# A change to a kernel

A Trainium2 kernel in raw Bass. Each change is traced through the code before it is run; then its result is given, and at the end why.

## The inputs

From the reference program:

~~~python
kernel_name = 'mk_dlrm_tower_d1_rec_r8_28bdd8'
~~~

The reference program's inputs, by name, type and shape:

~~~text
r_dense_t: float32 [512, 256]
ids: int32 [512, 26]
tbl_0: float32 [1250, 64]
tbl_1: float32 [12500, 64]
tbl_2: float32 [12500, 64]
tbl_3: float32 [1250, 64]
tbl_4: float32 [12500, 64]
tbl_5: float32 [1250, 64]
tbl_6: float32 [1250, 64]
tbl_7: float32 [1000, 64]
tbl_8: float32 [1250, 64]
tbl_9: float32 [1250, 64]
tbl_10: float32 [1000, 64]
tbl_11: float32 [1250, 64]
tbl_12: float32 [1250, 64]
tbl_13: float32 [1000, 64]
tbl_14: float32 [1000, 64]
tbl_15: float32 [125000, 64]
tbl_16: float32 [125000, 64]
tbl_17: float32 [1000, 64]
tbl_18: float32 [12500, 64]
tbl_19: float32 [1250, 64]
tbl_20: float32 [1250, 64]
tbl_21: float32 [1000, 64]
tbl_22: float32 [125000, 64]
tbl_23: float32 [12500, 64]
tbl_24: float32 [12500, 64]
tbl_25: float32 [1000, 64]
W_top1: float32 [768, 512]
b_top1: float32 [512]
W_top2: float32 [512, 256]
b_top2: float32 [256]
W_top3: float32 [256, 1]
L0_rec_Wd: float32 [128, 256]
L0_rec_gd: float32 [128]
L0_rec_bd: float32 [128]
L0_rec_Ws: float32 [128, 64]
L0_rec_gs: float32 [128]
L0_rec_bs: float32 [128]
L0_rec_Wsi: float32 [32, 26]
L0_rec_gsi: float32 [32]
L0_rec_bsi: float32 [32]
L0_rec_Wl: float32 [512, 528]
L0_rec_gl: float32 [512]
L0_rec_bl: float32 [512]
~~~

## The kernel

This version passes the check below. Parts that the changes do not touch are left out, as marked.

~~~python
from contextlib import ExitStack
import numpy as np
import concourse.bass as bass
from concourse import mybir
ALU = mybir.AluOpType
ACT = mybir.ActivationFunctionType
AX_X = mybir.AxisListType.X
F32 = mybir.dt.float32
BF16 = mybir.dt.bfloat16
I32 = mybir.dt.int32
P = 128
EPS = 1e-5
B = 512
NF = 26
D = 64
E = 128
PR = 32
DENSE = 256
OUT = 512
KEPT = 384
H1 = 512
H2 = 256
GROUP = 128
NG = B // GROUP
TILES = GROUP * NF // P
PAIRS = TILES // 2
HALF = TILES // 2
QS = 16
QUARTERS = GROUP // QS
BLOCKS = QUARTERS // 2
QUAD = 4 * D
ITEMS = 2 * PR + 3
SLOTS = QS // 4
NB = GROUP // 4
KC = PR // 8
ROW_ONE, ROW_S, ROW_XS = 32, 64, 96
ROWS_X = ROW_XS + 1
def span(k):
    return P * k // NF, (P * k + P - 1) // NF
SPANS = [span(k)[1] - span(k)[0] + 1 for k in range(HALF)]
AT = [sum(SPANS[:k]) for k in range(HALF)]
NSPAN = sum(SPANS)
def pieces(k):
    lo, hi = span(k)
    out = []
    for c in range(BLOCKS):
        a, b = max(lo, QS * c), min(hi, QS * c + QS - 1)
        if a <= b:
            out.append((c, (a - QS * c) * PR, (b - a + 1) * PR, (AT[k] + a - lo) * PR))
    return out
LAST_PAIR = [(QS * NF * (c + 1) - 1) // P for c in range(BLOCKS)]
FIRST_PAIR = [QS * NF * c // P for c in range(BLOCKS)]
STEPS = NG * PAIRS
QUADS = STEPS // 2
QUADS_AHEAD = 3
PROJECT_LAG, NORM_LAG, GRAM_LAG = 1, 2, 3
def due(step, lag):
    g, j = divmod(step - lag, PAIRS)
    return [BLOCKS * g + c for c in range(BLOCKS) if LAST_PAIR[c] == j and 0 <= g < NG]
def gram_entry(p, k):
    i, c = p % PR, KC * (p // PR) + k
    return None if i == c else (i, c) if i > c else (PR - 1 - i, PR - 1 - c)
STACKING = 16 * 4 * 4
ACT_PARTS = [(1, 1), (1, 2), (1, 3), (3, 2), (3, 3)]
POOL_PARTS = [(2, 0), (2, 1), (2, 2), (2, 3)]
DVE_PARTS = [(a, r) for a in range(4) for r in range(4) if (a, r) not in ACT_PARTS + POOL_PARTS]
EARLY = NB // 2
NTU, NPC = 2, 2
def wait_if_any(eng, semaphore, value):
    if value > 0:
        eng.wait_ge(semaphore, value)
def dlrm_tower(nc, t):
    ctx = ExitStack()
    with ctx:
        def sb(name, shape, dt=F32):
            return ctx.enter_context(nc.sbuf_tensor(name, shape, dt))
        def pb(name, shape):
            return ctx.enter_context(nc.psum_tensor(name, shape, F32))
        def sem(name):
            return ctx.enter_context(nc.semaphore(name))
# ... lines 81 to 95 left out
        T = sb("T", [P, GROUP // 2, ITEMS])
        gram = sb("gram", [P, 2, ITEMS, NB])
        z = [sb(f"z{i}", [P, 2, 4, KC, NB]) for i in range(2)]
        zm = [sb(f"zm{i}", [P, KC, 4, NB]) for i in range(2)]
        zx = [sb(f"zx{i}", [P, 4, NB]) for i in range(2)]
        f_bn = sb("f_bn", [P, 6])
        f_mv = sb("f_mv", [P, 2])
# ... lines 103 to 161 left out
        TU = [pb(f"tu{i}", [P, 512]) for i in range(NTU)]
        PC = [pb(f"pc{i}", [P, QS, PR]) for i in range(NPC)]
        PY = [pb(f"py{i}", [P, QS, PR]) for i in range(2)]
        PZ = pb("pz", [P, 512])
        PZv = PZ[:, 0:SLOTS * ITEMS].rearrange("p (b c) -> p c b", c=ITEMS)
        PF = pb("pf", [P, 512])
# ... lines 168 to 179 left out
        v_done = sem("v_done")
# ... lines 181 to 183 left out
        f_done = sem("f_done")
# ... lines 185 to 194 left out
        embT_ready = sem("embT_ready")
        wc_ready = sem("wc_ready")
        mbd_ready = sem("mbd_ready")
        u_sd_ready = sem("u_sd_ready")
        cs_ready = sem("cs_ready")
        ysq_ready = sem("ysq_ready")
        y_sd_ready = sem("y_sd_ready")
        xcol_ready = sem("xcol_ready")
        gram_ready = sem("gram_ready")
        f_sd_ready = sem("f_sd_ready")
        zT_ready = sem("zT_ready")
# ... lines 206 to 224 left out
        wg_ready = sem("wg_ready")
        multiplied = sem("multiplied")
        u_sum_ready = sem("u_sum_ready")
        u_ms_ready = sem("u_ms_ready")
# ... lines 229 to 231 left out
        y_r_ready = sem("y_r_ready")
        T_ready = sem("T_ready")
        f_bn_ready = sem("f_bn_ready")
        f_mv_ready = sem("f_mv_ready")
        f_r_ready = sem("f_r_ready")
        znorm_ready = sem("znorm_ready")
        stacked = [sem(f"stacked{i}") for i in range(2)]
        late_stacked = sem("late_stacked")
        linear_ready = sem("linear_ready")
        turned = sem("turned")
        merged = sem("merged")
        stored = sem("stored")
        def f_bank(g):
            return PF if g < NG - 1 else PY[0][:, :, :].rearrange("p b c -> p (b c)")
        def folded(g, a, r, columns):
            at = PR * (a % 2) + KC * r
            of = gram[PR * a:PR * a + PR, g % 2, at:at + KC, columns]
            row, k, column = of.ap
            return bass.AP(of.tensor, of.offset, [row, (NB * (PR - KC - 2 * KC * r), 2), k, column])
        def layer1(g, m):
            return PF[:, P * m:P * m + P] if g < NG - 1 else [*TU, *(c[:, :, :].rearrange("p b c -> p (b c)") for c in PC)][m][:, 0:P]
        def layer2(g, m):
            return PF[:, P * m:P * m + P] if g < NG - 1 else [PF, PZ][m][:, 0:P]
        def layer3(g):
            return PF[0:1, 0:GROUP] if g < NG - 1 else TU[0][0:1, 0:GROUP]
        block = ctx.enter_context(nc.Block())
        @block.sync
        def _(sp):
            sp.dma_start(index_parts[:, :], t["index_parts"]).then_inc(l_ids, 16)
            sp.dma_start(proj_w[:, :], t["proj_w"]).then_inc(l_proj, 16)
            sp.dma_start(bias9[:, 0:E], t["bs"].partition_broadcast(P)).then_inc(l_nine, 16)
            sp.dma_start(sel9[:, :, :], t["sel9"]).then_inc(l_nine, 16)
            sp.wait_ge(gathered[0], 32)
            for dst, src in ((wl, "wl"), (wlx, "wlx"), (gb, "gb"), (sel, "sel"), (gbsi, "gbsi"), (mask, "mask"),
                             (glbl, "glbl"), (w1, "w1"), (b1, "b1"), (w2, "w2"), (b2, "b2"), (w3, "w3")):
                sp.dma_start(dst[tuple(slice(None) for _ in dst.shape)], t[src]).then_inc(l_late, 16)
            def stack(g, samples):
                sp.wait_ge(gram_ready, g * QUARTERS + samples.stop // SLOTS)
                wait_if_any(sp, f_done, g - 1)
                for a in range(4):
                    for r in range(4):
                        sp.dma_start(z[g % 2][PR * r:PR * r + PR, :, a, :, samples], folded(g, a, r, samples)).then_inc(stacked[g % 2], 16)
            for g in range(NG - 1):
                stack(g, slice(0, NB))
            sp.wait_ge(y_ready, NG)
            sp.dma_start(t["out"].rearrange("b one -> one b"), y_row[:, :]).then_inc(stored, 16)
            sp.wait_ge(stored, 16)
        @block.gpsimd
        def _(pool):
            pool.memset(eps[:, :], EPS).then_inc(consts_ready, 1)
# ... lines 282 to 284 left out
            def gather(pairs):
                for pair in pairs:
                    g, j = divmod(pair, PAIRS)
                    if pair % 2 == 0:
                        wait_if_any(pool, t_done, pair // 2 + 1 - QUADS_AHEAD)
                    for half in range(2):
                        pool.indirect_dma_start(
                            emb[:, 2 * pair + half, :], None, t["tables"],
                            bass.IndirectOffsetOnAxis(ap=rows_at[:, 2 * g + half, j:j + 1], axis=0),
                        ).then_inc(gathered[pair], 16)
# ... lines 295 to 305 left out
            for i in range(2):
                pool.memset(zx[i][ROW_ONE:ROW_ONE + 1, :, :], 1.0).then_inc(consts_ready, 1)
            gather(range(6, STEPS))
            last = NG - 1
            pool.wait_ge(gram_ready, NG * QUARTERS - QUARTERS // 2)
            pool.wait_ge(f_done, last - 1)
            for a in range(4):
                for r in range(4):
                    pool.tensor_copy(z[last % 2][PR * r:PR * r + PR, :, a, :, 0:EARLY], folded(last, a, r, slice(0, EARLY)))
            pool.wait_ge(gram_ready, NG * QUARTERS)
            for a, r in POOL_PARTS:
                i = pool.tensor_copy(z[last % 2][PR * r:PR * r + PR, :, a, :, EARLY:], folded(last, a, r, slice(EARLY, NB)))
            i.then_inc(late_stacked, 1)
        @block.tensor
        def _(pe):
            def transposes(i):
                for half in range(2):
                    pe.wait_ge(gathered[2 * i + half], 32)
                    if half == 0:
                        wait_if_any(pe, multiplied, i + 1 - NTU)
                    mm = pe.transpose(TU[i % NTU][:, P * half:P * half + P],
                                      emb[:, 4 * i + 2 * half:4 * i + 2 * half + 2, :].rearrange("p t d -> p (t d)"), ident)
                mm.then_inc(t_done, 1)
            def spread_products(i):
                pe.wait_ge(embT_ready, i + 1)
                for half in range(2):
                    mm = pe.matmul(TU[i % NTU][:, QUAD + P * half:QUAD + P * half + P],
                                   embT[:, i % 2, P * half:P * half + P], mbd[:, :], start=True, stop=True)
                mm.then_inc(v_done, 1)
            def combine(g, j):
                pe.wait_ge(scaled, (g * PAIRS + j) // 2 + 1)
                if g == 0:
                    pe.wait_ge(wbd_ready, j + 1)
                of = emb[:, 2 * (g * PAIRS + j):2 * (g * PAIRS + j) + 2, :].rearrange("p t d -> p (t d)")
                for c, col, n, at in pieces(j):
                    m = BLOCKS * g + c
                    first = j == FIRST_PAIR[c]
                    if first:
                        wait_if_any(pe, cs_ready, m + 1 - NPC)
                    mm = pe.matmul(PC[m % NPC][:, :, :].rearrange("p b c -> p (b c)")[:, col:col + n], of,
                                   wbd[:, :, :].rearrange("p b c -> p (b c)")[:, at:at + n],
                                   start=first, stop=col + n == QS * PR, skip_group_check=True)
                    if j == LAST_PAIR[c]:
                        mm.then_inc(c_done, 1)
            def project(m):
                pe.wait_ge(cs_ready, m + 1)
                wait_if_any(pe, T_ready, 2 * m)
                if m == 0:
                    pe.wait_ge(bias_ready, 1)
                    pe.wait_ge(wg_ready, 1)
                for half in range(2):
                    at = slice(D * half, D * half + D)
                    pe.matmul(PY[half][:, :, :].rearrange("p b c -> p (b c)"), bias_l[at, :],
                              bias_r[at, :, :].rearrange("p b c -> p (b c)"),
                              start=True, stop=False, skip_group_check=True)
                for half in range(2):
                    at = slice(D * half, D * half + D)
                    mm = pe.matmul(PY[half][:, :, :].rearrange("p b c -> p (b c)"), wg[at, :],
                                   cs[at, m % 2, :, :].rearrange("p b c -> p (b c)"),
                                   start=False, stop=True, skip_group_check=True)
                mm.then_inc(y_done, 1)
            def gram_products(m, half):
                pe.wait_ge(T_ready, 2 * m + half + 1)
                if m % BLOCKS == 0 and half == 0:
                    pe.wait_ge(xcol_ready, m // BLOCKS + 1)
                wait_if_any(pe, gram_ready, 2 * m + half)
                at = QS // 2 * (2 * (m % BLOCKS) + half)
                for b in range(SLOTS):
                    for h in range(2):
                        of = T[:, at + 2 * b + h, :]
                        mm = pe.matmul(PZ[2 * PR * h:2 * PR * h + 2 * PR, ITEMS * b:ITEMS * (b + 1)],
                                       of[:, 0:2 * PR], of, start=True, stop=True)
                mm.then_inc(z_done, 1)
            def flat_layer(g, chunks):
                for k in chunks:
                    if k == 0:
                        pe.wait_ge(merged, g + 1)
                        pe.wait_ge(zx_xs_ready, g + 1)
                        if g < NG - 1:
                            wait_if_any(pe, y_ready, g)
                        if g == 0:
                            pe.wait_ge(wl5_ready, 1)
                            pe.wait_ge(wl_ready, KC)
                    if k < KC:
                        mm = pe.matmul(f_bank(g)[:, :], zm[g % 2][:, k, :, :].rearrange("p a b -> p (a b)"), wl[:, k, :],
                                       start=(k == 0), stop=False)
                    else:
                        pe.wait_ge(linear_ready, g + 1)
                        pe.matmul(f_bank(g)[:, :], zx[g % 2][0:ROWS_X, :, :].rearrange("p a b -> p (a b)"), wl5[0:ROWS_X, :],
                                  start=False, stop=True).then_inc(f_done, 1)
            def z_transposes(g):
                pe.wait_ge(znorm_ready, g + 1)
                for c in range(KEPT // P):
                    mm = pe.transpose(f_bank(g)[:, P * c:P * c + P], znorm[:, P * c:P * c + P], ident)
                mm.then_inc(tz_done, 1)
            def mlp1(g, columns, chunks=(3, 4, 0, 1, 2)):
                if 0 in chunks:
                    pe.wait_ge(zT_ready, g + 1)
                for m in columns:
                    for c in chunks:
                        rhs = zT[:, c, :] if c < 3 else denseT[:, c - 3, GROUP * g:GROUP * (g + 1)]
                        mm = pe.matmul(layer1(g, m), w1[:, c, P * m:P * m + P], rhs,
                                       start=(c == 3), stop=(c == 2))
                    if chunks[-1] == 2:
                        mm.then_inc(m1_done, 1)
            def mlp2(g):
                if g < NG - 1:
                    pe.wait_ge(h1_ready, (g + 1) * (H1 // P))
                    for m in range(H2 // P):
                        for c in range(H1 // P):
                            mm = pe.matmul(layer2(g, m), w2[:, c, P * m:P * m + P], h1[:, c, :],
                                           start=(c == 0), stop=(c == H1 // P - 1))
                else:
                    pe.wait_ge(y_ready, g)
                    for c in range(H1 // P):
                        pe.wait_ge(h1_ready, g * (H1 // P) + c + 1)
                        for m in range(H2 // P):
                            mm = pe.matmul(layer2(g, m), w2[:, c, P * m:P * m + P], h1[:, c, :],
                                           start=(c == 0), stop=(c == H1 // P - 1))
                mm.then_inc(m2_done, 1)
            def mlp3(g):
                pe.wait_ge(h2_ready, g + 1)
                for c in range(H2 // P):
                    mm = pe.matmul(layer3(g), w3[:, c:c + 1], h2[:, c, :],
                                   start=(c == 0), stop=(c == H2 // P - 1))
                mm.then_inc(m3_done, 1)
            def last_layers(g, since):
                if since == 9:
                    flat_layer(g, (0, 1))
                if since == 10:
                    flat_layer(g, (2, 3))
                if since == 11:
                    flat_layer(g, (4,))
                if since == 14:
                    z_transposes(g)
                if since == 15:
                    mlp1(g, (0, 1))
                if since == 16:
                    mlp1(g, (2, 3))
                if since == 18:
                    mlp2(g)
                if since == 20:
                    mlp3(g)
            def bias_sums():
                pe.wait_ge(wsi_ready, 1)
                pe.matmul(PZ[:, 0:PR], ones[0:NF, :], wsi_rows[0:NF, 0, :], start=True, stop=True).then_inc(sc_done, 1)
            def spread_matrix():
                pe.wait_ge(wsT_ready, 1)
                pe.transpose(TU[1][:, 0:P], wsT, ident).then_inc(wc_done, 1)
                pe.wait_ge(wc_ready, 1)
                pe.matmul(TU[1][:, P:2 * P], wc[:, :], wc[:, :], start=True, stop=True).then_inc(m_done, 1)
            def x_projected():
                pe.wait_ge(wd_ready, 1)
                pe.wait_ge(l_dense, 32)
                for g in range(NG):
                    for c in range(DENSE // P):
                        mm = pe.matmul(PF[:, E * g:E * g + E], denseT[:, c, GROUP * g:GROUP * (g + 1)], wdT[:, c, :],
                                       start=(c == 0), stop=(c == DENSE // P - 1))
                mm.then_inc(x_done, 1)
            def x_transposes():
                pe.wait_ge(x_rows_ready, 1)
                for g in range(NG):
                    mm = pe.transpose(PF[:, GROUP * g:GROUP * (g + 1)], x_rows[:, g, :], ident)
                mm.then_inc(xt_done, 1)
            def x_sums():
                pe.wait_ge(xT_ready, 1)
                pe.matmul(PF[0:1, :], ones[:, 0:1], xT[:, :], start=True, stop=True).then_inc(xs_done, 1)
            def folded_weights():
                pe.wait_ge(fold_ready, 1)
                pe.wait_ge(xs_ready, 1)
                for k in range(KC):
                    pe.matmul(PF[0:ROWS_X, :], fold[:, k, :], wl[:, k, :], start=(k == 0), stop=False)
                pe.matmul(PF[0:ROWS_X, :], foldx[:, :], wlx[:, :], start=False, stop=True).then_inc(w5_done, 1)
            pe.wait_ge(consts_ready, 2)
            pe.wait_ge(l_proj, 16)
            spread_matrix()
            bias_sums()
            x_projected()
            transposes(0)
            pe.wait_ge(mbd_ready, 1)
            spread_products(0)
            for step in range(STEPS):
                g, j = divmod(step, PAIRS)
                i = step // 2 + 1
                if step % 2 == 0 and i < QUADS:
                    transposes(i)
                combine(g, j)
                if step % 2 == 0 and i < QUADS:
                    spread_products(i)
                if step == 0:
                    x_transposes()
                if step == 3:
                    x_sums()
                if step == 8:
                    folded_weights()
                for m in due(step, PROJECT_LAG):
                    project(m)
                for m in due(step, GRAM_LAG):
                    gram_products(m, 0)
                for m in due(step, GRAM_LAG + 1):
                    gram_products(m, 1)
                for group in range(g):
                    last_layers(group, step - PAIRS * (group + 1))
            last = NG - 1
            end = BLOCKS * NG - 1
            gram_products(end - 1, 1)
            project(end)
            z_transposes(last - 1)
            mlp1(last, (0, 1, 2, 3), (3, 4))
            gram_products(end, 0)
            gram_products(end, 1)
            mlp1(last - 1, (0, 1, 2, 3))
            flat_layer(last, (0, 1, 2, 3, 4))
            mlp2(last - 1)
            mlp3(last - 1)
            z_transposes(last)
            mlp1(last, (0, 1, 2, 3), (0, 1, 2))
            mlp2(last)
            mlp3(last)
        @block.scalar
        def _(act):
# ... lines 527 to 529 left out
            def spread_matrix():
                act.wait_ge(wc_done, 1)
                act.activation(wc[:, :], TU[1][:, 0:P], ACT.Copy, scale=float(E) ** -0.5).then_inc(wc_ready, 1)
                act.wait_ge(m_done, 1)
                act.wait_ge(consts_ready, 3)
                act.activation(mbd[0:D, 0:D], TU[1][0:D, P:P + D], ACT.Copy)
                act.activation(mbd[D:P, D:P], TU[1][D:P, P + D:2 * P], ACT.Copy).then_inc(mbd_ready, 1)
            def embT_copy(i):
                act.wait_ge(t_done, i + 1)
                act.activation(embT[:, i % 2, :], TU[i % NTU][:, 0:QUAD], ACT.Copy).then_inc(embT_ready, 1)
            def u_spread(i):
                act.wait_ge(u_ms_ready, i + 1)
                act.activation(u_sd[:, i % 2, :], u_ms[:, i % 2, :], ACT.Sqrt).then_inc(u_sd_ready, 1)
            def c_copy(m):
                act.wait_ge(c_done, m + 1)
                wait_if_any(act, y_done, m - 1)
                act.activation(cs[:, m % 2, :, :], PC[m % NPC][:, :, :], ACT.Copy).then_inc(cs_ready, 1)
            def y_square(m):
                act.wait_ge(y_done, m + 1)
                for half in range(2):
                    act.activation(ysq[:, half, :, :], PY[half][:, :, :], ACT.Square,
                                   scale=float(PR) ** -0.5).then_inc(ysq_ready, 1)
            def y_spread(m):
                act.wait_ge(y_ms_ready, 2 * m + 2)
                act.activation(y_sd[:, m % 2, :, :], y_ms[:, m % 2, :, :], ACT.Sqrt, bias=eps[:, :]).then_inc(y_sd_ready, 1)
            def gram_copy(m, half):
                g, q = m // BLOCKS, 2 * (m % BLOCKS) + half
                act.wait_ge(z_done, 2 * m + half + 1)
                wait_if_any(act, stacked[g % 2], STACKING * (g // 2))
                act.activation(gram[:, g % 2, :, SLOTS * q:SLOTS * (q + 1)], PZv,
                               ACT.Copy).then_inc(gram_ready, 1)
            def x_columns(g):
                wait_if_any(act, z_done, g * QUARTERS)
                act.activation(T[:, :, 2 * PR:2 * PR + 2].rearrange("p (b h) s -> p b h s", h=2),
                               xT[:, GROUP * g:GROUP * (g + 1)].rearrange("p (h s b) -> p b h s", h=2, s=2), ACT.Copy).then_inc(xcol_ready, 1)
            def x_sums_copy(g):
                wait_if_any(act, f_done, g - 1)
                act.activation(zx[g % 2][ROW_XS:ROW_XS + 1, :, :].rearrange("p a b -> p (a b)"),
                               xs[ROW_XS:ROW_XS + 1, g, :, :].rearrange("p a b -> p (a b)"),
                               ACT.Copy).then_inc(zx_xs_ready, 1)
            def f_spread(g):
                act.wait_ge(f_mv_ready, g + 1)
                act.activation(f_sd[:, :], f_mv[:, 1:2], ACT.Sqrt, bias=eps[:, :]).then_inc(f_sd_ready, 1)
            def z_scaled(g):
                act.wait_ge(tz_done, g + 1)
                for c in range(KEPT // P):
                    a = act.activation(zT[:, c, :], f_bank(g)[:, P * c:P * c + P], ACT.Identity, scale=glbl[:, 0, c:c + 1], bias=glbl[:, 1, c:c + 1])
                a.then_inc(zT_ready, 1)
            def h1_relu(g):
                if g < NG - 1:
                    act.wait_ge(m1_done, (g + 1) * (H1 // P))
                for m in range(H1 // P):
                    if g == NG - 1:
                        act.wait_ge(m1_done, g * (H1 // P) + m + 1)
                    act.activation(h1[:, m, :], layer1(g, m), ACT.Relu, bias=b1[:, m:m + 1]).then_inc(h1_ready, 1)
            def h2_relu(g):
                act.wait_ge(m2_done, g + 1)
                for m in range(H2 // P):
                    a = act.activation(h2[:, m, :], layer2(g, m), ACT.Relu, bias=b2[:, m:m + 1])
                a.then_inc(h2_ready, 1)
            def y_copy(g):
                act.wait_ge(m3_done, g + 1)
                act.activation(y_row[0:1, GROUP * g:GROUP * (g + 1)], layer3(g),
                               ACT.Copy).then_inc(y_ready, 1)
            def last_layers(g, since):
                if since == 3:
                    x_sums_copy(g)
                if since == 12:
                    f_spread(g)
                if since == 14:
                    z_scaled(g)
                if since == 16:
                    h1_relu(g)
                if since == 19:
                    h2_relu(g)
                if since == 21:
                    y_copy(g)
            def late_stack(g, samples):
                for a, r in ACT_PARTS:
                    i = act.activation(z[g % 2][PR * r:PR * r + PR, :, a, :, samples], folded(g, a, r, samples), ACT.Copy)
                i.then_inc(late_stacked, 1)
            def x_spread():
                act.wait_ge(x_done, 1)
                for g in range(NG):
                    a = act.activation(xsq[:, g, :], PF[:, E * g:E * g + E], ACT.Square, scale=float(E) ** -0.5,
                                       accum_out=x_ms[:, g:g + 1])
                a.then_inc(x_ms_ready, 1)
                act.wait_ge(x_ms_ready, 1)
                act.activation(x_sd[:, :], x_ms[:, :], ACT.Sqrt, bias=eps[:, :]).then_inc(x_sd_ready, 1)
            def x_scaled():
                act.wait_ge(xt_done, 1)
                act.activation(xT[:, :], PF[:, :], ACT.Identity, scale=gdbd[:, 0:1],
                               bias=gdbd[:, 1:2]).then_inc(xT_ready, 1)
            act.wait_ge(consts_ready, 2)
            act.activation(warm[:, :], eps[:, :], ACT.Sqrt)
            spread_matrix()
            act.wait_ge(l_comb, 16)
            x_spread()
            embT_copy(0)
            u_spread(0)
            for step in range(STEPS):
                g, j = divmod(step, PAIRS)
                i = step // 2 + 1
                if step == 12:
                    act.wait_ge(l_late, 16 * 12)
                    act.wait_ge(consts_ready, 10)
                if step % 2 == 0 and i < QUADS:
                    embT_copy(i)
                for m in due(step, NORM_LAG):
                    y_spread(m)
                for m in due(step, 0):
                    c_copy(m)
                if step % 2 == 0 and i < QUADS:
                    u_spread(i)
                if step == 1:
                    x_scaled()
                if j == 4:
                    x_columns(g)
                if step == 4:
                    act.wait_ge(xs_done, 1)
                    act.activation(xs[ROW_XS:ROW_XS + 1, :, :, :].rearrange("p g a b -> p (g a b)"), PF[0:1, :],
                                   ACT.Copy).then_inc(xs_ready, 1)
                if step == 10:
                    act.wait_ge(w5_done, 1)
                    act.activation(wl5[0:ROWS_X, :], PF[0:ROWS_X, :], ACT.Copy).then_inc(wl5_ready, 1)
                for m in due(step, PROJECT_LAG):
                    y_square(m)
                for m in due(step, GRAM_LAG):
                    gram_copy(m, 0)
                for m in due(step, GRAM_LAG + 1):
                    gram_copy(m, 1)
                for group in range(g):
                    last_layers(group, step - PAIRS * (group + 1))
            last = NG - 1
            end = BLOCKS * NG - 1
            gram_copy(end - 1, 1)
            y_square(end)
            y_spread(end)
            z_scaled(last - 1)
            gram_copy(end, 0)
            gram_copy(end, 1)
            act.wait_ge(gram_ready, NG * QUARTERS)
            late_stack(last, slice(EARLY, NB))
            x_sums_copy(last)
            h1_relu(last - 1)
            f_spread(last)
            h2_relu(last - 1)
            z_scaled(last)
            y_copy(last - 1)
            h1_relu(last)
            h2_relu(last)
            y_copy(last)
        @block.vector
        def _(dve):
            steps = [0]
# ... lines 685 to 688 left out
            def centre(w, m, n):
                chain(dve.tensor_reduce(m, w, AX_X, ALU.add))
                chain(dve.tensor_scalar(m, m, -1.0 / n, None, ALU.mult))
                bc = m.unsqueeze(2).to_broadcast([*w.shape]) if len(w.shape) == 3 else m.to_broadcast([*w.shape])
                return dve.tensor_tensor(w, w, bc, ALU.add)
            def bias_parts():
                dve.wait_ge(l_nine, 32)
                dve.wait_ge(sc_done, 1)
                chain(dve.tensor_copy(bias9[:, E:], PZ[:, 0:PR]))
                chain(dve.tensor_copy(part[:, 0, :], bias9[:, :]))
                chain(dve.tensor_tensor(rest[:, 0, :], bias9[:, :], part[:, 0, :], ALU.subtract))
                chain(dve.tensor_copy(part[:, 1, :], rest[:, 0, :]))
                chain(dve.tensor_tensor(rest[:, 1, :], rest[:, 0, :], part[:, 1, :], ALU.subtract))
                chain(dve.tensor_copy(part[:, 2, :], rest[:, 1, :]))
                chain(dve.tensor_tensor(chosen[:, :, :], part[:, :, :], sel9[:, :, :], ALU.mult))
                chain(dve.tensor_reduce(acc9[:, :], chosen[:, :, :].rearrange("p i w -> p w i"), AX_X, ALU.add))
                chain(dve.tensor_copy(bias_l[:, :], acc9[:, 0:E]))
                dve.tensor_copy(bias_r[:, :, :], acc9[:, E:].unsqueeze(1).to_broadcast([P, QS, PR])).then_inc(bias_ready, 1)
            def place(k):
                n = SPANS[k]
                dve.tensor_tensor(wbd[:, AT[k]:AT[k] + n, :], wsi_rows[:, k, :].unsqueeze(1).to_broadcast([P, n, PR]),
                                  in_span[:, AT[k]:AT[k] + n].unsqueeze(2).to_broadcast([P, n, PR]),
                                  ALU.mult).then_inc(wbd_ready, 1)
            def x_normalised():
                dve.wait_ge(x_sd_ready, 1)
                dve.reciprocal(x_r[:, :], x_sd[:, :]).then_inc(x_r_ready, 1)
                dve.wait_ge(x_r_ready, 1)
                dve.tensor_tensor(x_rows[:, :, :], PF[:, :].rearrange("p (g e) -> p g e", e=E),
                                  x_r[:, :].unsqueeze(2).to_broadcast([P, NG, E]), ALU.mult).then_inc(x_rows_ready, 1)
            def fold_weights():
                dve.wait_ge(l_late, 16 * 12)
                dve.wait_ge(consts_ready, 10)
                ga, gB, ba, bB = (gb[:, i, :] for i in range(4))
                chain(dve.tensor_tensor(gg[:, 0, :], ga, gB, ALU.mult))
                chain(dve.tensor_tensor(gg[:, 1, :], ga, bB, ALU.mult))
                chain(dve.tensor_tensor(gg[:, 2, :], gB, ba, ALU.mult))
                chain(dve.tensor_tensor(gg[:, 3, :], ba, bB, ALU.mult))
                chain(dve.tensor_tensor(fold_b[:, :, :], sel[:, 1, :, :],
                                        gg[:, 2, :].unsqueeze(2).to_broadcast([P, KC, PR]), ALU.mult))
                to = fold[:, :, ROW_S:ROW_S + PR]
                chain(dve.tensor_tensor(to, sel[:, 0, :, :], gg[:, 1, :].unsqueeze(2).to_broadcast([P, KC, PR]), ALU.mult))
                chain(dve.tensor_tensor(to, to, fold_b[:, :, :], ALU.add))
                chain(dve.tensor_scalar(fold[:, :, ROW_ONE:ROW_ONE + 1], gg[:, 3, :].unsqueeze(2), float(E), None,
                                        ALU.mult))
                chain(dve.tensor_scalar(foldx[:, 0:PR], ident[0:PR, 0:PR], gbsi[:, 0:1], None, ALU.mult))
                dve.tensor_copy(foldx[:, ROW_XS:ROW_XS + 1], gbsi[:, 1:2]).then_inc(fold_ready, 1)
            def scale_wl(k):
                dve.wait_ge(w5_done, 1)
                dve.tensor_scalar(wl[:, k, :], wl[:, k, :], gg[:, 0, k:k + 1], None, ALU.mult).then_inc(wl_ready, 1)
            def gamma_weights():
                dve.tensor_tensor(wg[:, :], wsT, gs_b, ALU.mult).then_inc(wg_ready, 1)
            def u_sums(i):
                dve.wait_ge(v_done, i + 1)
                dve.tensor_tensor(prod[:, i % 2, :], TU[i % NTU][:, QUAD:2 * QUAD],
                                  emb[:, 4 * i:4 * i + 4, :].rearrange("p t d -> p (t d)"), ALU.mult).then_inc(multiplied, 1)
                dve.wait_ge(multiplied, i + 1)
                dve.tensor_reduce(u_sum[:, i % 2, :], prod[:, i % 2, :].rearrange("p (t d) -> p t d", d=D), AX_X,
                                  ALU.add).then_inc(u_sum_ready, 1)
                dve.wait_ge(u_sum_ready, i + 1)
                dve.tensor_scalar(u_ms[:, i % 2, :], u_sum[:, i % 2, :], 0.0, EPS, ALU.max, ALU.add).then_inc(u_ms_ready, 1)
            def scale_rows(i):
                dve.wait_ge(u_sd_ready, i + 1)
                dve.reciprocal(u_r[:, i % 2, :], u_sd[:, i % 2, :]).then_inc(u_r_ready, 1)
                dve.wait_ge(u_r_ready, i + 1)
                rows = emb[:, 4 * i:4 * i + 4, :]
                dve.tensor_tensor(rows, rows, u_r[:, i % 2, :].unsqueeze(2).to_broadcast([P, 4, D]),
                                  ALU.mult).then_inc(scaled, 1)
            def y_sums(m):
                for half in range(2):
                    dve.wait_ge(ysq_ready, 2 * m + half + 1)
                    dve.tensor_reduce(y_ms[:, m % 2, half, :], ysq[:, half, :, :], AX_X, ALU.add).then_inc(y_ms_ready, 1)
            def normalise(m):
                dve.wait_ge(y_sd_ready, m + 1)
                dve.reciprocal(y_r[:, m % 2, :, :], y_sd[:, m % 2, :, :]).then_inc(y_r_ready, 1)
                dve.wait_ge(y_r_ready, m + 1)
                at = QS * (m % BLOCKS)
                for half in range(2):
                    to = T[:, at + QS // 2 * half:at + QS // 2 * (half + 1), 0:2 * PR].rearrange("p b (s c) -> p b s c", s=2)
                    dve.tensor_tensor(to, PY[half][:, :, :].rearrange("p (b s) c -> p b s c", s=2),
                                      y_r[:, m % 2, half, :].rearrange("p (b s) -> p b s", s=2).unsqueeze(3)
                                      .to_broadcast([P, QS // 2, 2, PR]), ALU.mult).then_inc(T_ready, 1)
            def merge(g):
                dve.stream_shuffle(zm[g % 2][:, ::-1, :, :].rearrange("p k a b -> p a k b"), z[g % 2][:, 1, :, :, :],
                                   [PR - 1 - i for i in range(PR)]).then_inc(turned, 1)
                dve.wait_ge(turned, g + 1)
                dve.copy_predicated(zm[g % 2][:, :, :, :], mask[:, :].unsqueeze(2).unsqueeze(3).to_broadcast([P, KC, 4, NB]),
                                    z[g % 2][:, 0, :, :, :].rearrange("p a k b -> p k a b")).then_inc(merged, 1)
            def late_stack(g, samples):
                for a, r in DVE_PARTS:
                    i = dve.tensor_copy(z[g % 2][PR * r:PR * r + PR, :, a, :, samples], folded(g, a, r, samples))
                i.then_inc(late_stacked, 1)
            def z_stats(g):
                dve.wait_ge(f_done, g + 1)
                dve.bn_stats(f_bn[:, :], f_bank(g)[:, :]).then_inc(f_bn_ready, 1)
                dve.wait_ge(f_bn_ready, g + 1)
                dve.bn_aggr(f_mv[:, :], f_bn[:, :]).then_inc(f_mv_ready, 1)
            def z_normalised(g):
                dve.wait_ge(f_sd_ready, g + 1)
                dve.reciprocal(f_r[:, :], f_sd[:, :]).then_inc(f_r_ready, 1)
                dve.wait_ge(f_r_ready, g + 1)
                dve.tensor_scalar(znorm[:, :], f_bank(g)[:, 0:KEPT], f_mv[:, 0:1], f_r[:, :],
                                  ALU.subtract, ALU.mult).then_inc(znorm_ready, 1)
            def linear_features(g):
                dve.wait_ge(gram_ready, (g + 1) * QUARTERS)
                wait_if_any(dve, f_done, g - 1)
                for a in range(4):
                    of = gram[PR * a:PR * a + PR, g % 2, :, :]
                    dve.tensor_copy(zx[g % 2][0:PR, a, :], of[:, 2 * PR + a % 2, :])
                    i = dve.tensor_copy(zx[g % 2][ROW_S:ROW_S + PR, a, :], of[:, ITEMS - 1, :])
                i.then_inc(linear_ready, 1)
            def last_layers(g, since):
                if since == 4:
                    linear_features(g)
                if since == 8:
                    dve.wait_ge(stacked[g % 2], STACKING * (g // 2 + 1))
                    merge(g)
                if since == 12:
                    z_stats(g)
                if since == 13:
                    z_normalised(g)
            dve.wait_ge(l_proj, 16)
            centre(wsT, ws_m[:, :], E).then_inc(wsT_ready, 1)
            dve.wait_ge(l_comb, 16)
            chain(centre(wsi_rows, wsi_m[:, :], PR))
            dve.sem_inc(wsi_ready, 1)
            dve.wait_ge(wsT_ready, 1)
            gamma_weights()
            dve.wait_ge(l_dense, 32)
            centre(wdT[:, :, :], wd_m[:, :], E).then_inc(wd_ready, 1)
            place(0)
            place(1)
            bias_parts()
            u_sums(0)
            x_normalised()
            scale_rows(0)
            for step in range(STEPS):
                g, j = divmod(step, PAIRS)
                i = step // 2 + 1
                if step + 2 < HALF:
                    place(step + 2)
                if step % 2 == 0 and i < QUADS:
                    u_sums(i)
                for m in due(step, NORM_LAG):
                    normalise(m)
                if step % 2 == 0 and i < QUADS:
                    scale_rows(i)
                for m in due(step, PROJECT_LAG):
                    y_sums(m)
                if step == 6:
                    fold_weights()
                if 10 <= step < 10 + KC:
                    scale_wl(step - 10)
                for group in range(g):
                    last_layers(group, step - PAIRS * (group + 1))
            last = NG - 1
            end = BLOCKS * NG - 1
            z_normalised(last - 1)
            y_sums(end)
            normalise(end)
            dve.wait_ge(gram_ready, NG * QUARTERS)
            late_stack(last, slice(EARLY, NB))
            dve.wait_ge(late_stacked, 3)
            merge(last)
            linear_features(last)
            z_stats(last)
            z_normalised(last)
def layouts(inputs):
# ... lines 856 to 860 left out
    out = {"tables": np.concatenate(tables, axis=0)}
    half, c, b, s = np.meshgrid(np.arange(2), np.arange(BLOCKS), np.arange(SLOTS), np.arange(4), indexing="ij")
    order = (NB * s + SLOTS * (2 * c + half) + b).reshape(-1)
    ids = a["ids"].reshape(NG, GROUP, NF)[:, order].reshape(NG * TILES, P).T
    out["index_parts"] = np.concatenate([ids, base[row % NF].reshape(HALF, P).T], axis=1)
# ... lines 866 to 872 left out
    out["comb_w"] = np.concatenate([wsi_rows.reshape(P, HALF * PR), in_span, np.tile(a["L0_rec_gs"], (P, 1)),
                                    a["L0_rec_gd"][:, None], a["L0_rec_bd"][:, None]], axis=1)
    out["bs"] = a["L0_rec_bs"]
    sel9 = np.zeros((2, D, 3, E + PR), f32)
# ... lines 877 to 906 left out
def kernel(**inputs):
# ... lines 908 to 911 left out
    t = {k[:-5]: nc.dram_tensor(k, v.shape, mybir.dt.from_np(v.dtype), kind="ExternalInput").ap()
         for k, v in arrays.items()}
    t["out"] = nc.dram_tensor("y_dram", (B, 1), F32, kind="ExternalOutput").ap()
# ... lines 915 to 918 left out
~~~

## The check

Each version is built for the chip and then run in the instruction-level simulator with its race detector on. The run must end, and the outputs must be finite and agree with the reference within bounds. A version can fail by a data race, a semaphore race, a deadlock, NaN or inf, wrong values, a read of memory that it has not written, or a refusal by the build. The simulator fills memory that was never written with NaN and refuses most reads of bytes that still belong to an earlier tile.

## Change 1, to the kernel above

~~~diff
--- before.py
+++ after.py
@@ -53,14 +53,19 @@
 STEPS = NG * PAIRS
 QUADS = STEPS // 2
 QUADS_AHEAD = 3
-PROJECT_LAG, NORM_LAG, GRAM_LAG = 1, 2, 3
+COMBINE_LAG = 4
+COPY_LAG, PROJECT_LAG, SUM_LAG, NORM_LAG, LOW_LAG, HIGH_LAG = 4, 5, 6, 7, 8, 9
+LOOP = STEPS + COMBINE_LAG
 def due(step, lag):
     g, j = divmod(step - lag, PAIRS)
     return [BLOCKS * g + c for c in range(BLOCKS) if LAST_PAIR[c] == j and 0 <= g < NG]
+def transposed(step):
+    return step // 2 if step % 2 == 0 and step < STEPS else None
+def spread(step):
+    return step // 2 - 1 if step % 2 == 0 and 2 <= step < STEPS else QUADS - 1 if step == STEPS - 1 else None
 def gram_entry(p, k):
     i, c = p % PR, KC * (p // PR) + k
     return None if i == c else (i, c) if i > c else (PR - 1 - i, PR - 1 - c)
-STACKING = 16 * 4 * 4
 ACT_PARTS = [(1, 1), (1, 2), (1, 3), (3, 2), (3, 3)]
 POOL_PARTS = [(2, 0), (2, 1), (2, 2), (2, 3)]
 DVE_PARTS = [(a, r) for a in range(4) for r in range(4) if (a, r) not in ACT_PARTS + POOL_PARTS]
@@ -235,7 +240,7 @@
         f_mv_ready = sem("f_mv_ready")
         f_r_ready = sem("f_r_ready")
         znorm_ready = sem("znorm_ready")
-        stacked = [sem(f"stacked{i}") for i in range(2)]
+        stacked = sem("stacked")
         late_stacked = sem("late_stacked")
         linear_ready = sem("linear_ready")
         turned = sem("turned")
@@ -265,14 +270,6 @@
             for dst, src in ((wl, "wl"), (wlx, "wlx"), (gb, "gb"), (sel, "sel"), (gbsi, "gbsi"), (mask, "mask"),
                              (glbl, "glbl"), (w1, "w1"), (b1, "b1"), (w2, "w2"), (b2, "b2"), (w3, "w3")):
                 sp.dma_start(dst[tuple(slice(None) for _ in dst.shape)], t[src]).then_inc(l_late, 16)
-            def stack(g, samples):
-                sp.wait_ge(gram_ready, g * QUARTERS + samples.stop // SLOTS)
-                wait_if_any(sp, f_done, g - 1)
-                for a in range(4):
-                    for r in range(4):
-                        sp.dma_start(z[g % 2][PR * r:PR * r + PR, :, a, :, samples], folded(g, a, r, samples)).then_inc(stacked[g % 2], 16)
-            for g in range(NG - 1):
-                stack(g, slice(0, NB))
             sp.wait_ge(y_ready, NG)
             sp.dma_start(t["out"].rearrange("b one -> one b"), y_row[:, :]).then_inc(stored, 16)
             sp.wait_ge(stored, 16)
@@ -319,15 +316,17 @@
         @block.tensor
         def _(pe):
             def transposes(i):
+                wait_if_any(pe, embT_ready, i + 1 - NTU)
                 for half in range(2):
                     pe.wait_ge(gathered[2 * i + half], 32)
-                    if half == 0:
-                        wait_if_any(pe, multiplied, i + 1 - NTU)
                     mm = pe.transpose(TU[i % NTU][:, P * half:P * half + P],
                                       emb[:, 4 * i + 2 * half:4 * i + 2 * half + 2, :].rearrange("p t d -> p (t d)"), ident)
                 mm.then_inc(t_done, 1)
             def spread_products(i):
                 pe.wait_ge(embT_ready, i + 1)
+                wait_if_any(pe, multiplied, i + 1 - NTU)
+                if i == 0:
+                    pe.wait_ge(mbd_ready, 1)
                 for half in range(2):
                     mm = pe.matmul(TU[i % NTU][:, QUAD + P * half:QUAD + P * half + P],
                                    embT[:, i % 2, P * half:P * half + P], mbd[:, :], start=True, stop=True)
@@ -430,21 +429,21 @@
                                    start=(c == 0), stop=(c == H2 // P - 1))
                 mm.then_inc(m3_done, 1)
             def last_layers(g, since):
-                if since == 9:
+                if since == 14:
                     flat_layer(g, (0, 1))
-                if since == 10:
+                if since == 15:
                     flat_layer(g, (2, 3))
-                if since == 11:
+                if since == 16:
                     flat_layer(g, (4,))
-                if since == 14:
+                if since == 19:
                     z_transposes(g)
-                if since == 15:
+                if since == 20:
                     mlp1(g, (0, 1))
-                if since == 16:
+                if since == 21:
                     mlp1(g, (2, 3))
-                if since == 18:
+                if since == 23:
                     mlp2(g)
-                if since == 20:
+                if since == 25:
                     mlp3(g)
             def bias_sums():
                 pe.wait_ge(wsi_ready, 1)
@@ -481,42 +480,40 @@
             spread_matrix()
             bias_sums()
             x_projected()
-            transposes(0)
-            pe.wait_ge(mbd_ready, 1)
-            spread_products(0)
-            for step in range(STEPS):
-                g, j = divmod(step, PAIRS)
-                i = step // 2 + 1
-                if step % 2 == 0 and i < QUADS:
-                    transposes(i)
-                combine(g, j)
-                if step % 2 == 0 and i < QUADS:
-                    spread_products(i)
+            for step in range(LOOP):
+                if transposed(step) is not None:
+                    transposes(transposed(step))
+                if spread(step) is not None:
+                    spread_products(spread(step))
+                if step >= COMBINE_LAG:
+                    combine(*divmod(step - COMBINE_LAG, PAIRS))
                 if step == 0:
                     x_transposes()
-                if step == 3:
+                if step == 2:
                     x_sums()
-                if step == 8:
+                if step == 9:
                     folded_weights()
                 for m in due(step, PROJECT_LAG):
                     project(m)
-                for m in due(step, GRAM_LAG):
+                for m in due(step, LOW_LAG):
                     gram_products(m, 0)
-                for m in due(step, GRAM_LAG + 1):
+                for m in due(step, HIGH_LAG):
                     gram_products(m, 1)
-                for group in range(g):
+                for group in range(NG - 1):
                     last_layers(group, step - PAIRS * (group + 1))
             last = NG - 1
             end = BLOCKS * NG - 1
+            gram_products(end - 1, 0)
+            project(end)
             gram_products(end - 1, 1)
-            project(end)
+            mlp1(last, (0, 1, 2, 3), (3, 4))
             z_transposes(last - 1)
-            mlp1(last, (0, 1, 2, 3), (3, 4))
+            mlp1(last - 1, (0, 1))
             gram_products(end, 0)
             gram_products(end, 1)
-            mlp1(last - 1, (0, 1, 2, 3))
+            mlp1(last - 1, (2, 3))
+            mlp2(last - 1)
             flat_layer(last, (0, 1, 2, 3, 4))
-            mlp2(last - 1)
             mlp3(last - 1)
             z_transposes(last)
             mlp1(last, (0, 1, 2, 3), (0, 1, 2))
@@ -555,7 +552,7 @@
             def gram_copy(m, half):
                 g, q = m // BLOCKS, 2 * (m % BLOCKS) + half
                 act.wait_ge(z_done, 2 * m + half + 1)
-                wait_if_any(act, stacked[g % 2], STACKING * (g // 2))
+                wait_if_any(act, linear_ready, g - 1)
                 act.activation(gram[:, g % 2, :, SLOTS * q:SLOTS * (q + 1)], PZv,
                                ACT.Copy).then_inc(gram_ready, 1)
             def x_columns(g):
@@ -591,18 +588,28 @@
                 act.wait_ge(m3_done, g + 1)
                 act.activation(y_row[0:1, GROUP * g:GROUP * (g + 1)], layer3(g),
                                ACT.Copy).then_inc(y_ready, 1)
+            def stack(g, a):
+                if a == 0:
+                    act.wait_ge(gram_ready, QUARTERS * (g + 1))
+                    wait_if_any(act, merged, g - 1)
+                for r in range(4):
+                    i = act.activation(z[g % 2][PR * r:PR * r + PR, :, a, :, :], folded(g, a, r, slice(0, NB)), ACT.Copy)
+                if a == 3:
+                    i.then_inc(stacked, 1)
             def last_layers(g, since):
-                if since == 3:
+                if since == 9:
                     x_sums_copy(g)
-                if since == 12:
+                if 9 <= since < 13:
+                    stack(g, since - 9)
+                if since == 17:
                     f_spread(g)
-                if since == 14:
+                if since == 19:
                     z_scaled(g)
-                if since == 16:
+                if since == 21:
                     h1_relu(g)
-                if since == 19:
+                if since == 24:
                     h2_relu(g)
-                if since == 21:
+                if since == 26:
                     y_copy(g)
             def late_stack(g, samples):
                 for a, r in ACT_PARTS:
@@ -625,27 +632,24 @@
             spread_matrix()
             act.wait_ge(l_comb, 16)
             x_spread()
-            embT_copy(0)
-            u_spread(0)
-            for step in range(STEPS):
-                g, j = divmod(step, PAIRS)
-                i = step // 2 + 1
-                if step == 12:
+            for step in range(LOOP):
+                if step == 14:
                     act.wait_ge(l_late, 16 * 12)
                     act.wait_ge(consts_ready, 10)
-                if step % 2 == 0 and i < QUADS:
-                    embT_copy(i)
-                for m in due(step, NORM_LAG):
-                    y_spread(m)
-                for m in due(step, 0):
-                    c_copy(m)
-                if step % 2 == 0 and i < QUADS:
-                    u_spread(i)
+                if transposed(step) is not None:
+                    embT_copy(transposed(step))
                 if step == 1:
                     x_scaled()
-                if j == 4:
-                    x_columns(g)
-                if step == 4:
+                for m in due(step, COPY_LAG):
+                    c_copy(m)
+                for m in due(step, SUM_LAG):
+                    y_spread(m)
+                if spread(step) is not None:
+                    u_spread(spread(step))
+                for g in range(NG):
+                    if step == PAIRS * g + 9:
+                        x_columns(g)
+                if step == 3:
                     act.wait_ge(xs_done, 1)
                     act.activation(xs[ROW_XS:ROW_XS + 1, :, :, :].rearrange("p g a b -> p (g a b)"), PF[0:1, :],
                                    ACT.Copy).then_inc(xs_ready, 1)
@@ -654,17 +658,19 @@
                     act.activation(wl5[0:ROWS_X, :], PF[0:ROWS_X, :], ACT.Copy).then_inc(wl5_ready, 1)
                 for m in due(step, PROJECT_LAG):
                     y_square(m)
-                for m in due(step, GRAM_LAG):
+                for m in due(step, LOW_LAG):
                     gram_copy(m, 0)
-                for m in due(step, GRAM_LAG + 1):
+                for m in due(step, HIGH_LAG):
                     gram_copy(m, 1)
-                for group in range(g):
+                for group in range(NG - 1):
                     last_layers(group, step - PAIRS * (group + 1))
             last = NG - 1
             end = BLOCKS * NG - 1
+            gram_copy(end - 1, 0)
+            y_square(end)
             gram_copy(end - 1, 1)
-            y_square(end)
             y_spread(end)
+            f_spread(last - 1)
             z_scaled(last - 1)
             gram_copy(end, 0)
             gram_copy(end, 1)
@@ -672,10 +678,10 @@
             late_stack(last, slice(EARLY, NB))
             x_sums_copy(last)
             h1_relu(last - 1)
+            h2_relu(last - 1)
             f_spread(last)
-            h2_relu(last - 1)
+            y_copy(last - 1)
             z_scaled(last)
-            y_copy(last - 1)
             h1_relu(last)
             h2_relu(last)
             y_copy(last)
@@ -797,14 +803,14 @@
                     i = dve.tensor_copy(zx[g % 2][ROW_S:ROW_S + PR, a, :], of[:, ITEMS - 1, :])
                 i.then_inc(linear_ready, 1)
             def last_layers(g, since):
-                if since == 4:
+                if since == 10:
                     linear_features(g)
-                if since == 8:
-                    dve.wait_ge(stacked[g % 2], STACKING * (g // 2 + 1))
+                if since == 13:
+                    dve.wait_ge(stacked, g + 1)
                     merge(g)
-                if since == 12:
+                if since == 17:
                     z_stats(g)
-                if since == 13:
+                if since == 18:
                     z_normalised(g)
             dve.wait_ge(l_proj, 16)
             centre(wsT, ws_m[:, :], E).then_inc(wsT_ready, 1)
@@ -818,32 +824,29 @@
             place(0)
             place(1)
             bias_parts()
-            u_sums(0)
             x_normalised()
-            scale_rows(0)
-            for step in range(STEPS):
-                g, j = divmod(step, PAIRS)
-                i = step // 2 + 1
+            for step in range(LOOP):
                 if step + 2 < HALF:
                     place(step + 2)
-                if step % 2 == 0 and i < QUADS:
-                    u_sums(i)
+                if spread(step) is not None:
+                    u_sums(spread(step))
+                for m in due(step, SUM_LAG):
+                    y_sums(m)
                 for m in due(step, NORM_LAG):
                     normalise(m)
-                if step % 2 == 0 and i < QUADS:
-                    scale_rows(i)
-                for m in due(step, PROJECT_LAG):
-                    y_sums(m)
+                if spread(step) is not None:
+                    scale_rows(spread(step))
                 if step == 6:
                     fold_weights()
                 if 10 <= step < 10 + KC:
                     scale_wl(step - 10)
-                for group in range(g):
+                for group in range(NG - 1):
                     last_layers(group, step - PAIRS * (group + 1))
             last = NG - 1
             end = BLOCKS * NG - 1
+            z_stats(last - 1)
+            y_sums(end)
             z_normalised(last - 1)
-            y_sums(end)
             normalise(end)
             dve.wait_ge(gram_ready, NG * QUARTERS)
             late_stack(last, slice(EARLY, NB))
~~~

### Trace

1. The diff, hunk by hunk.
 - Constants: new lags 4 to 9, `LOOP = STEPS + 4`, helpers `transposed` and `spread`; `STACKING` goes.
 - `stacked` becomes one semaphore. SP's DMA `stack` goes.
 - `transposes(i)`: waits on `embT_ready` instead of `multiplied`. `spread_products(i)` gains the `multiplied` wait and `mbd_ready`. Banks TU[0], TU[1].
 - PE `last_layers`, main loop and tail are rescheduled (TU, PC, PY, PZ, PF).
 - `gram_copy` waits `linear_ready`. ACT gains `stack(g, a)` (gram, z). ACT loop and tail are rescheduled.
 - DVE `last_layers`, loop and tail are rescheduled.

2. Numbers. TILES=26, PAIRS=13, STEPS=52, QUADS=26, BLOCKS=4, LAST_PAIR=[3,6,9,12], FIRST_PAIR=[0,3,6,9], LOOP=56. `transposed` gives 0..25 on steps 0,2,..,50. `spread` gives 0 at step 2, 24 at step 50 and 25 at step 51. Each quad comes once.

3. Block coverage. Block 15 has last step 51, so c_copy is at 55 and project at 56 (tail: `project(end)`, `y_square(end)`, `y_spread(end)`, `y_sums(end)`, `normalise(end)`). Block 14 has last step 48: normalise at 55 (in the loop), gram halves at 56 and 57 (tail, both printed). Block 13 finishes at 54. No block is lost or repeated.

4. Groups. Group 2 has since 16 at step 55, so flat chunks run at 53, 54, 55 and stack at 48 to 51. The tails supply z_stats, f_spread, z_normalised, z_scaled, z_transposes, both mlp1 halves, h1_relu, mlp2, h2_relu, mlp3 and y_copy for it. Group 1's y_copy is at step 52, before flat_layer(2) at 53 waits `y_ready` 2. Complete.

5. Does ACT's stack read written data? `stack(g,0)` waits `gram_ready` 8(g+1); the last gram copy of g is at step 13(g+1)+8 and stack at 13(g+1)+9. The same-engine read-after-write has its semaphore. z reuse: `wait_if_any(act, merged, g - 1)` covers merge(g-2). gram reuse: `linear_ready` g-1 covers DVE's reads of g-2, and ACT's own reads in stack(g-2) are covered by DVE's wait for `stacked` g-1 ahead of merge(g-2) and z_stats(g-2), and ACT's wait for `f_mv_ready` g-1 in f_spread(g-2), ahead of gram_copy of g. `stacked` reaches g+1 on the last of 16 copies. The shapes are those of `late_stack` with more columns; ACT may read and write SBUF at quadrant starts. It closes.

6. embT reuse: embT_copy(i) waits `t_done` i+1. On PE, transposes(i) at step 2i follows spread_products(i-2) at step 2i-2, and the Trainium skill's TensorE page says matmuls complete in program order. Closed.

7. TU[1] at the start. Can transposes(1) at step 2, now ahead of the `mbd_ready` wait, overwrite `TU[1][..P:2P]` before ACT's mbd copies? Step 0's `x_transposes` waits `x_rows_ready`, which needs `x_sd_ready`, issued and completed after both mbd copies on ACT's FIFO. Closed.

8. TU in steady state, by bytes. transposes(i) writes columns 0:256; their reader is embT_copy(i-2), covered by `embT_ready` i-1. spread_products(i) writes 256:512; their reader is u_sums(i-2), covered by `multiplied` i-1. No bytes clash.

9. TU by bank. TU[k] is [P,512] fp32, 2048 bytes per partition: exactly one bank. Can PE write the low half while DVE reads the high half? First occurrence: step 2 issues transposes(1) and spread_products(0), then `v_done` = 1 releases DVE's `dve.tensor_tensor(prod..., TU[i % NTU][:, QUAD:2 * QUAD], ...)` on TU[0]. Step 4 issues transposes(2) to TU[0]: it waits `embT_ready` 1, already met before spread_products(0) ran, and `gathered[4]`, `gathered[5]`.

10. Does anything else order `multiplied` 1 before it? PE waits between are `xT_ready` at step 2 (ACT step 1, ahead of u_spread(0)) and none at step 3. The visible gather throttle is on `t_done`: pair 4 waits for a value of 0, and `t_done` says nothing of DVE. `multiplied` is first asked for by spread_products(2), after transposes(2), at step 6. No edge exists.

11. Middle trip, i=10 at step 20: transposes(10) writes TU[0]; u_sums(8) reads TU[0]. PE waited `embT_ready` 9, and at step 19 combine(15) waited `scaled` 15//2+1 = 8, so only u_sums(7) is known finished; u_sums(8) increments `multiplied` to 9. spread_products(9) at step 20 waits `multiplied` 8 and comes later anyway. Spread_products(8) at step 18 fed `v_done` 9, so the DVE read may run during the transposes. The hole recurs on every later trip up to 25.

12. Is it a fault? The skill's PSUM page says a TensorE write and a VectorE read on one bank and quadrant at the same time raise PSUM_COLLISION even at disjoint columns, and that guards must go by bank, not address. Both accesses cover all 128 partitions, so all quadrants. The removed `multiplied` wait was exactly that guard. embT_copy(10) on ACT can meet the same DVE read too.

13. Remaining PSUM order. PC: combine waits `cs_ready`; PY: project waits `T_ready` 2m; PZ: gram_products waits `gram_ready`. PF: x_sums at 2 waits `xT_ready`, folded_weights at 9 waits `xs_ready`, later groups wait `y_ready`. The tail's mlp1(last, (3,4)) writes TU and PC after project(end)'s `cs_ready` 16 and combine's `scaled` 26. These are ordered whole bank by whole bank.

14. Deadlock. The loop's cross waits point to equal or earlier steps: combine(0) at step 4 needs `scaled` 1 from DVE step 2; step 55 needs 26 from DVE step 51. Tail: DVE z_stats(2) needs flat at step 55; y_spread(15) follows y_sums(15); f_spread(2) then releases z_normalised(2); mlp2(2) needs h1_relu(2), whose earlier ACT waits end in `gram_ready` 32 and `f_done` 2, the latter met at step 42. flat_layer(last) needs merge(last), needing the three `late_stacked` increments, none of which needs mlp2. No cycle.

15. T reuse: project(m+4) follows gram_products(m) on PE. x_columns(g) at 13g+9 waits `z_done` 8g, complete at PE step 13g+8. gram_products(4g,0) at 13g+11 waits for it. Closed.

16. Weighing. Values, bytes, counts and progress hold. The single fault is the bank-level one: transposes(i) against u_sums(i-2) in one TU bank, from step 4. A checker that looks only at bytes would let it through, which leaves some doubt. The forecast is a PSUM bank conflict reported as a data race.

Verdict before the run: it fails with a data race (chance of passing: 27 in 100).

### Result

The version failed with a data race.

~~~text
PsumBankConflict: PSUM bank conflict (core 0): PE WRITE(tu0) and the earlier DVE READ(tu0) both use PSUM bank 0, partitions 0-31, and nothing orders them: the earlier instruction is DVE instruction #28 and engine PE is only synchronized with DVE instructions through #24.
Prior Instruction I-1997 : DVE TensorTensor wait:S[v_done]>=1 out=[dt.float32@prod_set:[[512, 128], [1, 256]]] in=[dt.float32@tu0_set+256:[[512, 128], [1, 256]], dt.float32@emb_set:[[6656, 128], [1, 256]]] op=AluOpType.mult  update:S[multiplied]++1
Current Instruction I-487 :  PE Matmult wait:S[gathered4]>=32 out=[dt.float32@tu0_set:[[512, 128], [1, 128]]] in=[dt.float32@proj_w_set:[[256, 128], [1, 128]], dt.float32@emb_set+512:[[6656, 128], [1, 128]]] start_tensor_calc=True stop_tensor_calc=True is_transpose=True tile_size=(128, 128) tile_position=(0, 0) 
~~~

## Trying a fix

Steps 9 to 12 found it. I-487 is `transposes(2)` writing tu0 columns 0:128 after `gathered4`; I-1997 is `u_sums(0)` reading tu0 from column 256. The lost `multiplied` guard must precede each transpose; `embT_ready` is already implied by `spread_products(i-2)`.

~~~diff
--- before.py
+++ after.py
@@ -317,5 +317,5 @@
         def _(pe):
             def transposes(i):
-                wait_if_any(pe, embT_ready, i + 1 - NTU)
+                wait_if_any(pe, multiplied, i + 1 - NTU)
                 for half in range(2):
                     pe.wait_ge(gathered[2 * i + half], 32)
~~~

`transposes(i)` now waits for `multiplied` i-1, so `u_sums(i-2)` has finished with the bank before the PE write and the later `embT_copy(i)`. PE supplies the needed `v_done` at step 2i-2, ahead of the new wait, and DVE reaches that `u_sums` in step 2i-2, so no cycle forms. Dropping the `embT_ready` wait loses nothing in PE's queue. The remaining risk is a second fault in the rescheduled tail that the early stop hid; recounting its banks showed none. Chance of passing: 87 in 100.

The patched version passed the check.

The run confirms that ordering `multiplied` ahead of the transposes removes the conflict and bares no deadlock or wrong value; the patched version was not run on a chip. It cures the fault. It gives up the overlap of `transposes(i)` with `u_sums(i-2)`. The wait kept in `spread_products` is now redundant. "Must precede each transpose" is too strong: i=0 and i=1 need none, and i=6 was already ordered.

## Why change 1 failed

The deciding rule is to guard PSUM by bank and quadrant, not by bytes; it is on the Trainium skill's PSUM page. The old kernel was protected by `wait_if_any(pe, multiplied, i + 1 - NTU)` inside `transposes`, ahead of both halves. That page measured a TensorE write against a VectorE read as PSUM_COLLISION with wrong reads, disjoint columns included, so a chip would be harmed when the two overlap in time (not run).

The trace in hindsight. The forecast was right, by the real cause; steps 9 and 10 decided it, down to `transposes(2)` and `gathered[4]`.

Step 11 is false in "The hole recurs on every later trip": at i=6, `gram_products(0, 0)` at step 11 waits `T_ready` 1, set by DVE at step 10 after `u_sums(4)`, so that trip is ordered. Trip 10 is open as stated.

Step 12 is false in "embT_copy(10) on ACT can meet the same DVE read too": ACT's `u_spread(8)` at step 18 waits `u_ms_ready` 9, which follows `u_sums(8)`, before `embT_copy(10)` at step 20.

The result settles the doubt of step 16: the checker works by bank. The pass of the patched version supports the deadlock and value checks of the other steps. Step 10 could see only part of the Pool program: the call that gathers pairs 0 to 5 is in left-out lines, and the message, with PE synchronized to DVE only through #24, confirms that no edge comes from there.

To carry over. When a PE wait is weakened from the last reader of a PSUM tensor to the reader of one half, check whether both halves lie in one 2 KiB bank; if so, every other engine's access to that bank in a 32-partition quadrant that the new write touches must be ordered before or after that write, whichever columns it uses.
